# Four-layer graph network on batched node features, sparse path with dense fallback

A Trainium2 kernel in Tile, and a series of changes to it. Each change is traced through the code, then its result is given.

The sparse path ranks the nodes by degree, builds gather indices `idx` and masks `marks`, and then works through 64 units: four layers, two groups of eight graphs, eight node tiles. For each unit the rows of a DRAM table are gathered by indirect DMA from GPSIMD into four `"e"` buffers, and VectorE, ScalarE and TensorE form scores, exponentials and sums. Python generators (`tails`, `fronts`, `slow`) are stepped between the parts, so that projections, queries, index building and the two halves of the previous unit's tail fill the engine queues. Semaphores are generated from the tile accesses; slots of pools such as `ones_`, `twos` and `banks` and the written order under `tc.manual_schedule()` bound what may overlap. The sparse path also checks its sums against `LIMIT`, and a dense path that handles two graphs per trip of its loop is the second path.

## The inputs

The reference program's inputs, by name, type and shape:

~~~text
x: float32 [16, 1024, 128]
adj: int32 [1024, 1024]
L0_gnn_Wq: float32 [128, 128]
L0_gnn_Wk: float32 [128, 128]
L0_gnn_Wv: float32 [128, 128]
L0_gnn_Wo: float32 [128, 128]
L0_gnn_bo: float32 [128]
L0_gnn_ln1_g: float32 [128]
L0_gnn_ln1_b: float32 [128]
L0_gnn_W1: float32 [128, 256]
L0_gnn_b1: float32 [256]
L0_gnn_W2: float32 [256, 128]
L0_gnn_b2: float32 [128]
L0_gnn_ln2_g: float32 [128]
L0_gnn_ln2_b: float32 [128]
L1_gnn_W: float32 [128, 128]
L1_gnn_a_src: float32 [128]
L1_gnn_a_dst: float32 [128]
L1_gnn_ln_gamma: float32 [128]
L1_gnn_ln_beta: float32 [128]
L2_gnn_Wq: float32 [128, 128]
L2_gnn_Wk: float32 [128, 128]
L2_gnn_Wv: float32 [128, 128]
L2_gnn_Wo: float32 [128, 128]
L2_gnn_bo: float32 [128]
L2_gnn_ln1_g: float32 [128]
L2_gnn_ln1_b: float32 [128]
L2_gnn_W1: float32 [128, 256]
L2_gnn_b1: float32 [256]
L2_gnn_W2: float32 [256, 128]
L2_gnn_b2: float32 [128]
L2_gnn_ln2_g: float32 [128]
L2_gnn_ln2_b: float32 [128]
L3_gnn_Wq: float32 [128, 128]
L3_gnn_Wk: float32 [128, 128]
L3_gnn_Wv: float32 [128, 128]
L3_gnn_Wo: float32 [128, 128]
L3_gnn_bo: float32 [128]
L3_gnn_ln1_g: float32 [128]
L3_gnn_ln1_b: float32 [128]
L3_gnn_W1: float32 [128, 256]
L3_gnn_b1: float32 [256]
L3_gnn_W2: float32 [256, 128]
L3_gnn_b2: float32 [128]
L3_gnn_ln2_g: float32 [128]
L3_gnn_ln2_b: float32 [128]
~~~

## The kernel

This version passes the check below. Parts that the changes do not touch are left out, as marked.

~~~python
from contextlib import ExitStack
from itertools import islice
import numpy as np
import concourse.bacc as bacc
import concourse.bass as bass
import concourse.tile as tile
from concourse import mybir
from concourse._compat import with_exitstack
from concourse.hw_specs import get_activation_tables
from concourse.bass_utils import run_bass_kernel_spmd
from concourse.masks import make_identity
F32 = mybir.dt.float32
BF16 = mybir.dt.bfloat16
I32 = mybir.dt.int32
AF = mybir.ActivationFunctionType
ALU = mybir.AluOpType
PSUM = bass.MemoryType.PSUM
DRAM = bass.MemoryType.DRAM
P = 128
D = 128
H = 8
HD = 16
FF = 256
F = FF // P
EPS = 1e-5
SLOPE = 0.2
NEG = -(2.0**100)
FLOOR = -(2.0**99)
TINY = 1e-30
ATTN = ("Wq", "Wk", "Wv", "Wo", "bo", "ln1_g", "ln1_b", "W1", "b1", "W2", "b2", "ln2_g", "ln2_b")
GAT = ("W", "a_src", "a_dst", "ln_gamma", "ln_beta")
LAYERS = (("L0", ATTN), ("L1", GAT), ("L2", ATTN), ("L3", ATTN))
B = 16
N = 1024
T = N // P
GR = 2
G = B // GR
HF = 2
GH = G // HF
ROW = G * D
S = 4
J = P // 32
ROWS = (
# ... lines 44 to 48 left out
CAPS = (
# ... lines 50 to 52 left out
TOP = max(map(max, CAPS))
QUADS = TOP // S
MIX = J
def row_of(t, j):
    return ROWS[j][t]
SORTED_CAPS = [0] * (T * J)
MOVES = [0] * (T * J)
# ... lines 60 to 63 left out
COUNT = [[c // S for c in _caps] for _caps in CAPS]
QUARTERS = []
# ... lines 66 to 70 left out
SHARED = [sorted({j for j, _ in _q}) for _q in QUARTERS]
PIECES = []
# ... lines 73 to 76 left out
PLACE = {
    (_t, *_c): _n for _t in range(T) for _n, _c in enumerate(sum(PIECES[_t], []))
}
MOST = max(sum(map(len, _pieces)) for _pieces in PIECES)
MARK = {}
for _t in range(T):
    for _j in range(J):
        for _r in range(COUNT[_t][_j]):
            MARK[_t, _j, _r] = len(MARK)
    for _j in SHARED[_t]:
        MARK[_t, MIX, _j] = len(MARK)
def of_piece(v, piece):
    a, b = piece[0][0], piece[-1][0]
    if len(piece) == 2 and a == b:
        return v[:, a : a + 1].to_broadcast([v.shape[0], 2, v.shape[2]])
    return v[:, a : b + 1 : max(b - a, 1)]
STEPS = 13
GRAPH_STEPS = 7
LATE = (1, 1, 2, 2)
EDGES = 4
AHEAD = 4
LIMIT = 1e25
BOTH = list(get_activation_tables("gen3")).index("natural_log_exp_and_others")
def rows_of(v, n=P):
    return bass.AP(tensor=v.tensor, offset=v.offset, ap=[[0, n], [1, v.shape[0]]])
@with_exitstack
def sparse_path(ctx: ExitStack, tc: tile.TileContext, a: dict, out: bass.AP, flag):
    nc = tc.nc
    const = ctx.enter_context(tc.tile_pool(name="const", bufs=1))
    dram = ctx.enter_context(tc.tile_pool(name="dram", bufs=1, space=DRAM))
    banks = ctx.enter_context(tc.tile_pool(name="banks", bufs=4, space=PSUM))
    ybanks = ctx.enter_context(tc.tile_pool(name="ybanks", bufs=2, space=PSUM))
    accs = ctx.enter_context(tc.tile_pool(name="accs", bufs=1, space=PSUM))
    def bank(shape):
        return banks.tile(shape, F32, tag="ps", name="ps")
    ident = const.tile([P, P], F32, name="ident")
    make_identity(nc, ident)
    centre = const.tile([P, P], F32, name="centre")
    nc.vector.tensor_scalar(centre, ident, 1.0 / D, None, ALU.subtract)
    rep = const.tile([P, J, S, 32], F32, name="rep")
# ... lines 117 to 122 left out
    def rep_of(j, whole=False):
        q = slice(0, P) if whole else slice(32 * j, 32 * j + 32)
        return rep[q, j].rearrange("p s n -> p (s n)")
# ... lines 126 to 131 left out
    root = const.tile([P, 1], F32, name="root")
    nc.vector.memset(root, (EPS / D) ** 0.5)
    idx = const.tile([P, 2, T, J, QUADS], I32, name="idx")
    marks = const.tile([P, len(MARK), 32], F32, name="marks")
    nc.gpsimd.memset(marks, 0.0)
    places = const.tile([P, GR, T], I32, name="places")
    halves = const.tile([P, HF], I32, name="halves")
    bad = const.tile([P, T], F32, name="bad")
    seen = const.tile([P, 2, G * H], F32, name="seen")
    nc.gpsimd.memset(seen, 0.0)
    wts = ctx.enter_context(tc.tile_pool(name="wts", bufs=2))
    states = ctx.enter_context(tc.tile_pool(name="states", bufs=2))
    inputs = ctx.enter_context(tc.tile_pool(name="inputs", bufs=4))
    gathers = ctx.enter_context(tc.tile_pool(name="gathers", bufs=EDGES))
    reps = ctx.enter_context(tc.tile_pool(name="reps", bufs=2))
    ones_ = ctx.enter_context(tc.tile_pool(name="ones_", bufs=1))
    twos = ctx.enter_context(tc.tile_pool(name="twos", bufs=2))
    exps = ctx.enter_context(tc.tile_pool(name="exps", bufs=2))
    scratch = ctx.enter_context(ExitStack())
    s1 = scratch.enter_context(tc.tile_pool(name="s1", bufs=1))
    s3 = scratch.enter_context(tc.tile_pool(name="s3", bufs=3))
    def gather_buffer():
        return gathers.tile([P, max(4 * ROW, J * (ROW + G))], F32, tag="e", name="e")
    little = const.tile([P, T * TOP + 32 + 4 * J * QUADS], F32, name="little")
    at = [0]
    def some(*shape, dtype=F32):
        n = at[0]
        at[0] += int(np.prod(shape))
        t = little[:, n : at[0]]
        t = t if dtype == F32 else t.bitcast(dtype)
        return t.rearrange("p (j k) -> p j k", k=shape[-1])
    lists, mark32 = some(T, TOP), some(1, 32)
    val, used = some(J, QUADS), some(J, QUADS)
    val_i, part = some(J, QUADS, dtype=I32), some(J, QUADS, dtype=I32)
    def fetch_edges(fetch):
        edges = s3.tile([P, N], I32, tag="edges", name="edges")
        fetch(edges)
        return edges
    def graph(wide):
        def by_columns(t):
            return fetch_edges(
                lambda e: nc.sync.dma_start(e, a["adj"][t * P : (t + 1) * P, :])
            )
        ahead = [by_columns(t) for t in range(3)]
        yield 0
        iota, values, vs = wide[3][:, :N], wide[3][:, N : 2 * N], wide[3][:, 2 * N : 4 * N]
        junk = wide[1][:, :N]
        sel = wide[1][:T, N : 2 * N].rearrange("k (t n) -> k t n", n=P)
        nc.gpsimd.memset(wide[1], 0.0)
        whole = wide[1][:, 2 * N : 3 * N].bitcast(I32)
        nc.gpsimd.iota(whole, pattern=[[1, N]], base=0, channel_multiplier=0)
        cols_i = s1.tile([P, 2, T], I32, name="cols_i")
        nc.gpsimd.iota(cols_i[:, 0, :], pattern=[[0, T]], base=0, channel_multiplier=1)
        nc.gpsimd.iota(cols_i[:, 1, :], pattern=[[1, T]], base=0, channel_multiplier=0)
        nc.gpsimd.memset(lists, 0.0)
        for e in wide[3:] + wide[:1] + wide[2:3]:
            nc.gpsimd.memset(e, 0.0)
        caps = s1.tile([P, T + T * J], F32, name="caps")
        cols = s1.tile([P, 2, T], F32, name="cols")
        nid = s1.tile([P, T], F32, name="nid")
        three = s1.tile([P, T, 3], BF16, name="three")
        deg = s1.tile([P, T], F32, name="deg")
        for t in range(T):
            nc.vector.tensor_scalar(
                junk, ahead[t], 0.0, 0.0, ALU.not_equal, ALU.add, accum_out=deg[:, t : t + 1]
            )
            if t + 3 < T:
                ahead.append(by_columns(t + 3))
            if t == 4:
                nc.sync.dma_start(caps, a["caps"])
                nc.vector.tensor_copy(cols, cols_i)
                nc.vector.tensor_copy(iota, whole)
                nc.vector.scalar_tensor_tensor(
                    nid, cols[:, 1, :], float(P), cols[:, 0, :], ALU.mult, ALU.add
                )
                nc.vector.tensor_copy(
                    sel,
                    ident[:T, :T].rearrange("k (t o) -> k t o", o=1).to_broadcast([T, T, P]),
                )
                nc.vector.tensor_reduce(
                    mark32.rearrange("p o i -> p (o i)"),
                    ident.rearrange("p (s i) -> p i s", i=32),
                    mybir.AxisListType.X, ALU.add,
                )
                for k in range(2):
                    nc.vector.tensor_copy(three[:, :, k], cols[:, k, :])
            yield 1 + t // 4
        nc.vector.tensor_scalar(three[:, :, 2], deg, 255.0, None, ALU.min)
        def over_partitions(col):
            ps = bank([T, P])
            nc.tensor.transpose(ps, col, ident)
            turn = s1.tile([T, P], F32, tag="turn", name="turn")
            nc.vector.tensor_copy(turn, ps)
            dst = accs.tile([P, HF, GH * D], F32, tag="acc", name="acc")
            dst = dst.rearrange("p h d -> p (h d)")
            for t in range(T):
                nc.tensor.matmul(
                    dst[:, t * P : (t + 1) * P], sel[:, t, :], turn, start=True, stop=True
                )
            return dst
        key = s1.tile([P, T], F32, name="key")
        nc.vector.scalar_tensor_tensor(key, deg, float(N), nid, ALU.mult, ALU.subtract)
        keys = over_partitions(key)
        rank = s1.tile([P, T], F32, name="rank")
        for t in range(T):
            nc.vector.tensor_scalar(
                junk, keys, key[:, t : t + 1], 0.0, ALU.is_gt, ALU.add,
                accum_out=rank[:, t : t + 1],
            )
            yield 1
        rank_i = s1.tile([P, T], I32, name="rank_i")
        ranks = s1.tile([P, T], F32, name="ranks")
        nc.vector.tensor_copy(rank_i, rank)
        nc.vector.tensor_scalar(rank_i, rank_i, 5, None, ALU.logical_shift_right)
        nc.vector.tensor_copy(ranks, rank_i)
        which = junk[:, : T * T * J].rearrange("p (t k) -> p t k", t=T)
        nc.vector.tensor_tensor(
            which,
            ranks.rearrange("p (t o) -> p t o", o=1).to_broadcast([P, T, T * J]),
            iota[:, : T * J].rearrange("p (o k) -> p o k", o=1).to_broadcast([P, T, T * J]),
            ALU.is_equal,
# ... lines 253 to 258 left out
        where = s1.tile([P, T], F32, name="where")
        nc.vector.tensor_reduce(where, which, mybir.AxisListType.X, ALU.add)
        nc.vector.tensor_tensor(where, where, rank, ALU.add)
        pack = s1.tile([P, T], F32, name="pack")
        nc.vector.tensor_scalar(pack, nid, -1.0, float(2 * N * N + N), ALU.mult, ALU.add)
        nc.vector.scalar_tensor_tensor(pack, where, -2.0 * N, pack, ALU.mult, ALU.add)
        perm = s1.tile([P, T, N], BF16, name="perm")
        ids = bank([P, T, 3])
        for t in range(T):
            nc.vector.tensor_scalar(perm[:, t, :], iota, rank[:, t : t + 1], None, ALU.is_equal)
            for q in range(T):
# ... lines 270 to 275 left out
                nc.tensor.matmul(
                    ids[:, q, :], perm[:, t, q * P : (q + 1) * P], three[:, t, :],
                    start=False, stop=(t == T - 1 and q == T - 1),
                )
            if t == 0:
                spread = over_partitions(pack)
                nc.scalar.copy(values, spread)
            yield 0
        node = s1.tile([P, T], F32, name="node")
        sorted_ = s1.tile([P, T, 3], F32, name="sorted")
        nc.vector.tensor_copy(sorted_, ids)
        nc.vector.scalar_tensor_tensor(
            node, sorted_[:, :, 1], float(P), sorted_[:, :, 0], ALU.mult, ALU.add
        )
        node_i = s1.tile([P, T], I32, name="node_i")
        nc.vector.tensor_copy(node_i, node)
        ahead = []
        def by_position(q):
            return fetch_edges(lambda e: nc.gpsimd.indirect_dma_start(
                out=e, out_offset=None, in_=a["adj"][:, :],
                in_offset=bass.IndirectOffsetOnAxis(ap=node_i[:, q : q + 1], axis=0),
            ))
# ... lines 298 to 300 left out
        there = s1.tile([P, T], F32, name="there")
# ... lines 302 to 310 left out
        for h in range(HF):
            nc.vector.tensor_scalar(
                halves[:, h : h + 1], there[:, T - 1 :], float(GR * HF), float((GR - 1) * HF + h),
                ALU.mult, ALU.add,
            )
        low = s1.tile([P, T], F32, name="low")
# ... lines 317 to 319 left out
        yield 2
        for at, q in enumerate(order):
            v = vs[:, :N]
            nc.vector.scalar_tensor_tensor(v, ahead[at], 0.0, values, ALU.not_equal, ALU.mult)
            if at + 3 < T:
                ahead.append(by_position(order[at + 3]))
            top = -(-max(SORTED_CAPS[q * J : (q + 1) * J]) // 8) * 8
            for k in range(0, top, 8):
                nc.vector.max(lists[:, q, k : k + 8], v)
                if k + 8 < top:
                    last, v = v, vs[:, N:] if k % 16 == 0 else vs[:, :N]
                    nc.vector.match_replace(v, lists[:, q, k : k + 8], last, 0.0)
                yield 1
            if 0 < at < 5:
                yield ("load", "spread", "queries", "slots")[at - 1]
    def slots():
        def spread(q):
            ps = bank([P, J, TOP])
            for j in range(J):
                nc.tensor.matmul(
                    ps[:, j, :], rep_of(j, True), lists[:, row_of(q, j), :],
                    start=True, stop=True,
                )
            return ps
        for q in range(T):
            ps = spread(q)
            yield
            if q:
                yield
                yield
            for s in range(S):
                at = slice(32 * s, 32 * s + 32)
                nc.vector.tensor_copy(
                    val[at], ps[at].rearrange("p j (k s) -> p j k s", s=S)[:, :, :, s]
                )
            first = SHARED[q][0]
            to = COUNT[q][first]
            for s, (j, of) in enumerate(QUARTERS[q]):
                if j != first or of % S != s:
                    at = slice(32 * s, 32 * s + 32)
                    nc.vector.tensor_copy(
                        val[at, first, to : to + 1], ps[at, j, of : of + 1]
                    )
            def flat(v):
                return v.rearrange("p j k -> p (j k)")
            nc.vector.tensor_copy(flat(val_i), flat(val))
            for k, (by, op) in enumerate(
                ((2 * N - 1, ALU.bitwise_and), (11, ALU.logical_shift_right))
            ):
                nc.vector.tensor_scalar(flat(part), flat(val_i), by, None, op)
                nc.vector.tensor_scalar(
                    flat(idx[:, k, q]), flat(part), -1.0, float(N), ALU.mult, ALU.add
                )
            nc.vector.tensor_scalar(flat(used), flat(val), 0.0, None, ALU.is_gt)
            for j in range(J):
                c, n = MARK[q, j, 0], COUNT[q][j]
                nc.vector.tensor_tensor(
                    marks[:, c : c + n, :],
                    used[:, j, :n].rearrange("p (k o) -> p k o", o=1).to_broadcast([P, n, 32]),
                    mark32.to_broadcast([P, n, 32]),
                    ALU.mult,
                )
            for s, (j, _) in enumerate(QUARTERS[q]):
                at = slice(32 * s, 32 * s + 32)
                nc.vector.tensor_tensor(
                    marks[at, MARK[q, MIX, j], :],
                    used[at, first, to : to + 1].to_broadcast([32, 32]),
                    mark32[at, 0, :],
                    ALU.mult,
                )
            yield
    w = {}
    def centred(t, width):
        m = wts.tile([P, width // D], F32, tag=f"mean{width // D}", name="mean")
        rows = t.rearrange("p (f d) -> p f d", d=D)
        nc.vector.tensor_reduce(m, rows, mybir.AxisListType.X, ALU.add)
        nc.vector.tensor_scalar(m, m, 1.0 / D, None, ALU.mult)
        nc.vector.tensor_tensor(
            rows, rows, m.rearrange("p (f o) -> p f o", o=1).to_broadcast([P, width // D, D]),
            ALU.subtract,
        )
    def load_weights(layer):
        t = wts.tile([P, 2 * D], F32, tag="Wkv", name="Wkv")
        nc.sync.dma_start(t[:, :D], a[f"{layer}_gnn_Wk"])
        nc.sync.dma_start(t[:, D:], a[f"{layer}_gnn_Wv"])
        w[layer, "Wkv"] = t
        yield
        for name in ATTN:
            src = a[f"{layer}_gnn_{name}"]
            if name in ("Wq", "Wo", "W1"):
                t = wts.tile([P, src.shape[1]], F32, tag=name, name=name)
                nc.sync.dma_start(t, src)
            elif name == "W2":
                t = wts.tile([P, F, D], F32, tag=name, name=name)
                nc.sync.dma_start(t, src.rearrange("(f p) d -> p f d", p=P))
            elif name == "b1":
                t = wts.tile([P, F], F32, tag=name, name=name)
                with nc.allow_non_contiguous_dma(reason="a bias, once"):
                    nc.sync.dma_start(t, src.rearrange("(f p) -> p f", p=P))
            elif name.startswith("ln") or name in ("b2", "bo"):
                t = wts.tile([P, 1], F32, tag=name, name=name)
                nc.sync.dma_start(t, src.rearrange("(p o) -> p o", o=1))
            else:
                continue
            w[layer, name] = t
        yield
        centred(w[layer, "Wo"], D)
        centred(w[layer, "W2"].rearrange("p f d -> p (f d)"), F * D)
        ps = bank([P, F])
        for f in range(F):
            nc.tensor.matmul(
                ps[:, f : f + 1], w[layer, "W1"][:, f * P : (f + 1) * P], w[layer, "b2"],
                start=True, stop=True,
            )
        yield
        nc.vector.tensor_tensor(w[layer, "b1"], w[layer, "b1"], ps, ALU.subtract)
        nc.vector.tensor_tensor(w[layer, "ln1_b"], w[layer, "ln1_b"], w[layer, "b2"], ALU.add)
    wg = const.tile([P, D + 2], F32, name="wg")
    def load_graph_weights():
        for name in GAT[3:]:
            t = const.tile([P, 1], F32, name=name)
# ... lines 441 to 443 left out
        ends = const.tile([P, 2], F32, name="ends")
# ... lines 445 to 452 left out
        wgT = wts.tile([P, P], F32, tag="Wo", name="wgT")
# ... lines 454 to 460 left out
    for l, (_, names) in enumerate(LAYERS):
        for g in range(GR):
            width = 2 * ROW if names is ATTN else ROW + G
            tables[l, g] = dram.tile([N, width], F32, name=f"table{l}{g}")
    kept = {
        (l, g): dram.tile([T, P, HF, GH * P], F32, name=f"kept{l}{g}")
# ... lines 467 to 470 left out
    def project(l, g, t, h, x, kv=None):
# ... lines 472 to 474 left out
        if LAYERS[l][1] is ATTN:
            if kv is None:
                kv = twos.tile([P, 2, GH, D], F32, tag="kv", name="kv")
# ... lines 478 to 494 left out
        kv = twos.tile([P, GH * D + GH], F32, tag="kv", name="kv")
        if h == 0:
            srcs[g, t] = const.tile([P, G], F32, name=f"src{g}{t}")
# ... lines 498 to 515 left out
    def normed(y, dve=False):
        z = twos.tile([P, GH, D], F32, tag="o", name="z")
        total = smalls.tile([P, GH], F32, tag="total", name="total")
        if dve:
            nc.vector.tensor_copy(z, y)
            nc.vector.tensor_tensor(z, z, y, ALU.mult)
            nc.vector.tensor_reduce(total, z, mybir.AxisListType.X, ALU.add)
            nc.vector.tensor_scalar(total, total, 1.0 / D, EPS, ALU.mult, ALU.add)
        else:
            for i in range(GH):
                nc.scalar.activation(
                    z[:, i, :], y[:, i, :], AF.Square, scale=D**-0.5, bias=root,
                    accum_out=total[:, i : i + 1],
                )
        yield
        rstd = smalls.tile([P, GH], F32, tag="rstd", name="rstd")
        nc.scalar.activation(rstd, total, AF.Ln)
        nc.scalar.activation(rstd, rstd, AF.Exp, scale=-0.5)
        if dve:
            nc.vector.tensor_tensor(
                z, y,
                rstd.rearrange("p (g o) -> p g o", o=1).to_broadcast([P, GH, D]), ALU.mult,
            )
            return z
        for i in range(GH):
            nc.scalar.activation(z[:, i, :], y[:, i, :], AF.Copy, scale=rstd[:, i : i + 1])
        return z
    def turned(z, dst, gain=None, shift=None, dve=False):
        ps = bank([P, GH, P])
        for i in range(GH):
            nc.tensor.transpose(ps[:, i, :], z[:, i, :], ident)
        if dve and gain is None:
            nc.vector.tensor_copy(dst, ps)
        elif dve:
            nc.vector.tensor_scalar(dst, ps, gain, shift, ALU.mult, ALU.add)
        elif gain is None:
            nc.scalar.copy(dst, ps)
        else:
            nc.scalar.activation(dst, ps, AF.Identity, bias=shift, scale=gain)
    def over_graphs(v):
        return v.rearrange("p (o d) -> p o d", o=1).to_broadcast([P, GH, D])
    leaving = {}
    def finish(l, g, t, h, z, gain, shift, dve=False):
        if l + 1 < len(LAYERS):
            wanted[0] = True
            while held[0]:
                advance(slow)
            wanted[0] = False
            busy[0] += 1
            xn = states.tile([P, GH, P], F32, tag="xT", name="xT")
            turned(z, xn, gain, shift)
            yield "free"
            yield from project(l + 1, g, t, h, xn)
            busy[0] -= 1
            return
        xn = states.tile([P, GH, P], F32, tag="xT", name="xT")
        turned(z, xn, gain, shift, dve)
        yield
        if h == 0:
            leaving[g, t] = twos.tile([P, HF, GH, D], F32, tag="kv", name="outs")
        o = leaving[g, t]
        turned(xn, o[:, h], dve=dve)
        yield
        yield
        if (l, g, t) == units[-1]:
            nc.gpsimd.indirect_dma_start(
                out=out.rearrange("n (k c) -> (n k) c", k=GR * HF),
                out_offset=bass.IndirectOffsetOnAxis(ap=halves[:, h : h + 1], axis=0),
                in_=o[:, h].rearrange("p g d -> p (g d)"), in_offset=None,
            )
        elif h + 1 == HF:
            nc.gpsimd.indirect_dma_start(
                out=out.rearrange("n (k c) -> (n k) c", k=GR),
                out_offset=bass.IndirectOffsetOnAxis(ap=places[:, g, t : t + 1], axis=0),
                in_=o.rearrange("p h g d -> p (h g d)"), in_offset=None,
            )
    def hidden():
        return ones_.tile([P, F * GH * P], F32, tag="f1", name="f1")
    def queries_of_shared():
        return ones_.tile([P, ROW], F32, tag="qx", name="qx")
    def attention_tail(l, g, t, h, o):
        layer = LAYERS[l][0]
        p = {n: w[layer, n] for n in ATTN if (layer, n) in w}
        xt = xs[l, g, t][:, h]
        last = (l, g, t) == units[-1]
        dve = last and h > 0
        for _ in range(0 if last else h):
            yield
        oT = twos.tile([P, GH, P], F32, tag="oT", name="oT")
        turned(o, oT, dve=dve)
        if dve:
            nc.vector.tensor_scalar(xt, xt, p["bo"], None, ALU.add)
        else:
            nc.scalar.activation(xt, xt, AF.Identity, bias=p["bo"])
        yield
        ps = ybanks.tile([P, GH, D], F32, tag="yps", name="yps")
# ... lines 612 to 617 left out
        x1 = twos.tile([P, GH, P], F32, tag="oT", name="x1")
# ... lines 619 to 621 left out
        for f in range(F):
# ... lines 623 to 631 left out
            else:
                nc.scalar.activation(f1[:, f, :], ps, AF.Relu, bias=p["b1"][:, f : f + 1])
        yield
        ps = ybanks.tile([P, GH, D], F32, tag="yps", name="yps")
# ... lines 636 to 642 left out
        yield
# ... lines 644 to 646 left out
    def graph_tail(l, g, t, h, o):
        for _ in range(h):
            yield
        ps = ybanks.tile([P, GH, D], F32, tag="yps", name="yps")
# ... lines 651 to 662 left out
    def natural(g, t, h, rows, kv=None):
        xn = states.tile([P, GH, P], F32, tag="xT", name="xT")
        turned(rows, xn)
        yield
        yield from project(0, g, t, h, xn, kv)
    def columns(g, h, n=1):
        at = (g * HF + h) * GH * D
        return slice(at, at + n * GH * D)
    busy, held, wanted = [0], [False], [False]
    def at_leisure(g):
        def fetch(k):
            rows = ones_.tile([P, GH, D], F32, tag=("xg", "xh")[k % 2], name="xg")
            if k < T * HF:
                nc.sync.dma_start(
                    rows.rearrange("p g d -> p (g d)"),
                    a["x"][k // HF * P : (k // HF + 1) * P, columns(g, k % HF)],
                )
            return rows
        ahead = [fetch(0), fetch(1)]
        yield
        for k in range(T * HF):
            steps = natural(g, k // HF, k % HF, ahead.pop(0))
            held[0] = True
            next(steps)
            ahead.append(fetch(k + 2))
            yield
            yield from steps
            held[0] = False
            if wanted[0]:
                yield
    def at_once(g):
        spare = reps.tile([P, J, ROW], F32, tag="qr", name="spare")
        def fetch(t):
            if t < T:
                nc.sync.dma_start(
                    spare[:, t % J, :], a["x"][t * P : (t + 1) * P, columns(g, 0, HF)]
                )
# ... lines 700 to 702 left out
        for t in range(T):
# ... lines 704 to 706 left out
            for h in range(HF):
                kv = None
                if h:
                    kv = (hidden, queries_of_shared)[t % 2]()
                    kv = kv.rearrange("p (c g d) -> p c g d", c=2, d=D)
                both.append(natural(g, t, h, rows[:, h], kv))
            while both:
                advance(both)
                yield
    def exponents():
        return exps.tile([P, MOST * G * H], F32, tag="ex", name="ex")
    units = [(l, g, t) for l in range(len(LAYERS)) for g in range(GR) for t in range(T)]
    parts = []
    for u, (l, g, t) in enumerate(units):
        todo = list(PIECES[t])
        while todo:
            some = [todo.pop(0)]
            if LAYERS[l][1] is GAT and todo and sum(map(len, some + todo[:1])) <= J:
                some.append(todo.pop(0))
            parts.append((u, some))
    es, prs, exs, qs, qx, ofs, accums = {}, {}, {}, {}, {}, {}, {}
    def is_attention(u):
        return LAYERS[units[u][0]][1] is ATTN
    def loaded(u):
# ... lines 731 to 733 left out
        xs[units[u]] = inputs.tile([P, HF, GH, P], F32, tag="x", name="x")
# ... lines 735 to 752 left out
    def queries(u):
        l, g, t = units[u]
        if not is_attention(u):
# ... lines 756 to 763 left out
            ofs[u] = smalls.tile([P, J + 1, G], F32, tag="of", name="of")
            nc.scalar.copy(ofs[u], ps)
            return
        qs[u] = reps.tile([P, J, ROW], F32, tag="qr", name="qr")
        for h in range(HF):
            q = ones_.tile([P, GH * D], F32, tag="q", name="q")
# ... lines 770 to 778 left out
            for j in range(J):
                ps = bank([P, GH * D])
                nc.tensor.matmul(ps, rep_of(j), q[32 * j : 32 * j + 32], start=True, stop=True)
                pss.append(ps)
            for j in range(J):
                nc.scalar.copy(qs[u][:, j, h * GH * D : (h + 1) * GH * D], pss[j])
            yield
    def shared(u):
        qx[u] = queries_of_shared()
        of = [j for j, _ in QUARTERS[units[u][2]]]
        for j in sorted(set(of)):
            at = slice(32 * of.index(j), 32 * (S - of[::-1].index(j)))
            if of[: S].count(j) * 32 == at.stop - at.start:
                nc.sync.dma_start(qx[u][at], qs[u][at, j, :])
                continue
            for s in range(S):
                if of[s] == j:
                    at = slice(32 * s, 32 * s + 32)
                    nc.sync.dma_start(qx[u][at], qs[u][at, j, :])
    def gathered(i):
        if i >= len(parts):
            return
        u, pieces = parts[i]
        if u == T:
            while slow:
                while busy[0] and not held[0]:
                    advance(tails)
                advance(slow)
        l, g, t = units[u]
        width = tables[l, g].shape[1]
        many = 2 if is_attention(u) else J
        e = gather_buffer()
        es[i] = e[:, : many * width].rearrange("p (k c) -> p k c", k=many)
        for k, (j, r) in enumerate(sum(pieces, [])):
            if j == MIX:
                j, r = SHARED[t][0], COUNT[t][SHARED[t][0]]
            nc.gpsimd.indirect_dma_start(
                out=es[i][:, k, :], out_offset=None, in_=tables[l, g][:, :],
                in_offset=bass.IndirectOffsetOnAxis(
                    ap=idx[:, min(l, 1), t, j, r : r + 1], axis=0
                ),
                bounds_check=N - 1, oob_is_err=False,
            )
    def products(i):
        u, (piece,) = parts[i]
        n = len(piece)
        prs[i] = [prods.tile([P, 2, ROW], F32, tag="pr", name="pr")]
        nc.vector.tensor_tensor(
            prs[i][0][:, :n, :], es[i][:, :n, :ROW],
            qx[u].rearrange("p (o c) -> p o c", o=1) if (MIX, 0) in piece
            else of_piece(qs[u], piece),
            ALU.mult,
        )
    def exs_of(i):
        u, pieces = parts[i]
        t = units[u][2]
        c, n = PLACE[(t, *pieces[0][0])], sum(map(len, pieces))
        return exs[u][:, c : c + n, :], n
    def exponentials(i):
# ... lines 838 to 840 left out
        sc = smalls.tile([P, es[i].shape[1], G * heads], F32, tag="sc", name="sc")
# ... lines 842 to 862 left out
    def weighted(i, k0):
# ... lines 864 to 869 left out
        if not is_attention(u):
            prs.setdefault(i, []).append(prods.tile([P, 2, ROW], F32, tag="pr", name="pr"))
# ... lines 872 to 889 left out
    def summed(i):
# ... lines 891 to 897 left out
        if u not in accums:
            accums[u] = accs.tile([P, HF, GH * D], F32, tag="acc", name="acc")
# ... lines 900 to 910 left out
    def divided(u):
# ... lines 912 to 916 left out
        both = smalls.tile([P, 2, G * heads], F32, tag="both", name="both")
        yield
        nc.vector.reciprocal(both[:, 1, :], den)
        for h in range(HF):
            o = twos.tile([P, GH, D], F32, tag="o", name="o")
            nc.vector.tensor_tensor(
# ... lines 923 to 925 left out
                .rearrange("p (a o) -> p a o", o=1)
                .to_broadcast([P, GH * heads, d]),
                ALU.mult,
            )
            tails.append((attention_tail if heads > 1 else graph_tail)(l, g, t, h, o))
        nc.scalar.copy(both[:, 0, :], den)
        yield
        n = G * heads
        nc.gpsimd.tensor_tensor(seen[:, :, :n], seen[:, :, :n], both, ALU.add)
    tails = []
    fronts = []
    loads = []
    slow = []
    free = []
    def advance(gens):
        for gen in list(gens):
            got = next(gen, "end")
            if got == "end":
                gens.remove(gen)
            elif got == "free":
                free.append(gen)
    pace = [0.0, 0.0]
    def idle():
        return slow if held[0] or not busy[0] else []
    def others():
        pace[0] += pace[1]
        while pace[0] >= 1.0:
            advance(tails)
            pace[0] -= 1.0
        while True:
            gens = fronts or loads or idle()
            if not gens:
                break
            got = next(gens[0], "end")
            if got == "end":
                gens.pop(0)
                continue
            if got == "idle":
                advance(idle())
            break
        for _ in range(eager[0]):
            advance(idle())
    eager = [1]
    with tc.manual_schedule():
        wide = [gather_buffer() for _ in range(EDGES)]
        setup, entry, weights = graph(wide), at_once(0), load_weights("L0")
        next(setup)
        next(weights)
        next(entry)
        more = [weights, load_graph_weights()]
        rest = slots()
# ... lines 977 to 996 left out
        prods = ctx.enter_context(tc.tile_pool(name="prods", bufs=4))
        smalls = ctx.enter_context(tc.tile_pool(name="smalls", bufs=3))
        slow.append(at_leisure(1))
        second = loaded(1)
        next(second)
        for i in range(AHEAD - 1):
            gathered(i)
        nc.gpsimd.memset(wide[3], 0.0)
        gathered(AHEAD - 1)
        fronts.extend([islice(rest, 4), second] + more)
        closing, sizes = None, ()
        begun = 0
        for i in range(len(parts) + 2):
            here = i < len(parts)
            u = parts[i][0] if here else len(units)
            if here:
                l = units[u][0]
                eager[0] = 1 if u < 2 else 0
                if i and parts[i - 1][0] != u:
                    begun = i
                    if u < T - 1:
                        fronts.append(islice(rest, 4))
                    if l + 1 < len(LAYERS) and LAYERS[l + 1][1] is ATTN:
                        if units[u][1:] == (0, 1):
                            more = load_weights(LAYERS[l + 1][0])
                            next(more)
                            next(more)
                        if units[u][1:] == (0, 4):
                            fronts.append(more)
                if is_attention(u):
                    products(i)
# ... lines 1028 to 1047 left out
            if 0 < i <= len(parts):
# ... lines 1049 to 1053 left out
                for _ in sizes:
                    pass
            if closing is not None and here:
                while any(gen not in free for gen in tails):
                    advance(tails)
                next(closing)
                sizes, closing = closing, None
                passes = 3 if is_attention(u) else 4
                steps = STEPS if is_attention(done) else GRAPH_STEPS
                steps -= LATE[units[done][0]]
                pace[:] = 0.0, steps / (passes * sum(part[0] == u for part in parts) - 1)
            others()
            if i + 1 >= len(parts) or parts[i + 1][0] != u:
                while fronts:
                    advance(fronts)
        while tails:
            advance(tails)
        for _ in closing:
            pass
        while tails:
            advance(tails)
    fine = smalls.tile([P, 2, G * H], F32, tag="both", name="fine")
    nc.vector.tensor_scalar(fine, seen, LIMIT, None, ALU.is_lt)
    counts = const.tile([P, 3], F32, name="counts")
    nc.vector.tensor_reduce(counts[:, 0:1], fine, mybir.AxisListType.XY, ALU.min)
# ... lines 1079 to 1081 left out
    one = const.tile([P, 1], F32, name="one")
# ... lines 1083 to 1087 left out
def dense_path(ctx: ExitStack, tc: tile.TileContext, a: dict, out: bass.AP):
# ... lines 1089 to 1092 left out
    HS = 32
    G = 2
    J = H // G
    W = 512
    NW = N // W
    TW = W // P
    assert NW == 2
    const = ctx.enter_context(tc.tile_pool(name="const", bufs=1))
    two = ctx.enter_context(tc.tile_pool(name="two", bufs=2))
    nodes = ctx.enter_context(tc.tile_pool(name="nodes", bufs=4))
    one = ctx.enter_context(tc.tile_pool(name="one", bufs=1))
    probs = ctx.enter_context(tc.tile_pool(name="probs", bufs=4))
    small = ctx.enter_context(tc.tile_pool(name="small", bufs=4))
    big = ctx.enter_context(tc.tile_pool(name="big", bufs=3, space=PSUM))
    sm = ctx.enter_context(tc.tile_pool(name="sm", bufs=2, space=PSUM))
    def bank(shape, dtype=F32):
        return sm.tile(shape, dtype, tag="sm", name="ps")
    def rows(v, n=P):
        return bass.AP(tensor=v.tensor, offset=v.offset, ap=[[0, n], [1, v.shape[0]]])
    def over_nodes(t):
        return t.rearrange("p (o d) -> p o d", o=1).to_broadcast([P, T, D])
    ident = const.tile([P, P], F32, name="ident")
    make_identity(nc, ident)
    identb = const.tile([P, P], BF16, name="identb")
    nc.vector.tensor_copy(identb, ident)
    behind = const.tile([P, 1], F32, name="behind")
# ... lines 1119 to 1121 left out
    power = const.tile([P, T], F32, name="power")
    nc.vector.memset(power, -0.5)
    tops, vals = [], []
    for i in range(2):
        t = const.tile([P, T, G, P], F32, name=f"top{i}")
        nc.gpsimd.memset(t, 0.0)
        tops.append(t)
        v = const.tile([P, T, H, HS], F32, name=f"val{i}")
# ... lines 1130 to 1132 left out
    mask = const.tile([P, T, N], BF16, name="mask")
    maskT = const.tile([P, T, N], BF16, name="maskT")
    for t in range(T):
        edges = probs.tile([P, N], I32, tag="p", name="edges")
# ... lines 1137 to 1144 left out
    for layer, names in LAYERS:
        for name in names:
            src = a[f"{layer}_gnn_{name}"]
            tag = f"{layer}{name}"
            if name in ("Wq", "Wk"):
                t = const.tile([P, G, J, HS], F32, name=tag)
# ... lines 1151 to 1156 left out
            elif name in ("Wv", "Wo", "W", "W1"):
                t = const.tile([P, src.shape[1]], F32, name=tag)
                nc.sync.dma_start(t, src)
            elif name == "W2":
                t = const.tile([P, F, D], F32, name=tag)
                nc.sync.dma_start(t, src.rearrange("(f p) d -> p f d", p=P))
            elif name == "b1":
                t = const.tile([P, F], F32, name=tag)
                with nc.allow_non_contiguous_dma(reason="a bias, once"):
                    nc.sync.dma_start(t, src.rearrange("(f p) -> p f", p=P))
            elif name == "a_src":
                t = const.tile([P, 1], F32, name=tag)
                nc.sync.dma_start(t, src.rearrange("(p o) -> p o", o=1))
            elif name == "a_dst":
                c = const.tile([P, 1], F32, name=tag + "c")
                nc.sync.dma_start(c, src.rearrange("(p o) -> p o", o=1))
                t = const.tile([P, P], F32, name=tag)
                nc.vector.tensor_copy(t, c.to_broadcast([P, P]))
            else:
                t = const.tile([P, D], F32, name=tag)
                nc.sync.dma_start(t, rows(src))
            w[layer, name] = t
    def transposed(src, dst):
        for i in range(NW):
            ps = bank([P, TW, P])
            for k in range(TW):
                nc.tensor.transpose(ps[:, k, :], src[:, i * TW + k, :], ident)
            nc.scalar.copy(dst[:, i * W : (i + 1) * W], ps.rearrange("p k n -> p (k n)"))
    def layer_norm(y, gain, shift, dst):
        mv = small.tile([P, T, 2], F32, tag="mv", name="mv")
        for t in range(T):
            st = small.tile([P, 6], F32, tag="st", name="st")
            nc.vector.bn_stats(st, y[:, t, :])
            nc.vector.bn_aggr(mv[:, t, :], st)
        rstd = small.tile([P, T], F32, tag="rstd", name="rstd")
# ... lines 1192 to 1199 left out
    def attention(p, xr, i):
        top, val = tops[i % 2], vals[i % 2]
        xT = one.tile([P, N], F32, tag="xT", name="xT")
        transposed(xr, xT)
        xb = one.tile([P, T, D], F32, tag="xb", name="xb")
        nc.gpsimd.tensor_tensor(xb, xr, over_nodes(p["bo"]), ALU.add)
        q = two.tile([P, G, N], F32, tag="q", name="q")
        k = two.tile([P, G, N], F32, tag="k", name="k")
# ... lines 1208 to 1231 left out
        for t in range(T):
            for g in range(G):
                so_far = small.tile([P, J], F32, tag="so_far", name="so_far")
                for c in range(NW):
                    cols = slice(c * W, (c + 1) * W)
                    s = [big.tile([P, 2, W], F32, tag="big", name="s") for _ in range(J // 2)]
# ... lines 1238 to 1261 left out
        o = one.tile([P, T, D], F32, tag="o", name="o")
        for g in range(G):
            for c in range(NW):
# ... lines 1265 to 1267 left out
                def scores(t):
                    s = [big.tile([P, 2, W], F32, tag="big", name="s") for _ in range(J // 2)]
# ... lines 1270 to 1279 left out
                    for half in range(J // 2):
                        e[t, half] = probs.tile([P, 2, W], F32, tag="p", name="e")
# ... lines 1282 to 1291 left out
                sums = two.tile([P, W], F32, tag="sums", name="sums")
# ... lines 1293 to 1298 left out
                rec = small.tile([P, TW, J, 1], F32, tag="rec", name="rec")
# ... lines 1300 to 1308 left out
        oT = one.tile([P, N], F32, tag="oT", name="oT")
        transposed(o, oT)
        y = one.tile([P, T, D], F32, tag="y", name="y")
# ... lines 1312 to 1321 left out
        x1 = one.tile([P, T, D], F32, tag="oT", name="x1")
        layer_norm(y, p["ln1_g"], p["ln1_b"], x1)
        x1T = one.tile([P, N], F32, tag="x1T", name="x1T")
        transposed(x1, x1T)
        nc.gpsimd.tensor_tensor(x1, x1, over_nodes(p["b2"]), ALU.add)
        f1 = one.tile([P, F, N], F32, tag="f1", name="f1")
# ... lines 1328 to 1335 left out
        y = one.tile([P, T, D], F32, tag="y", name="y")
# ... lines 1337 to 1348 left out
        xn = nodes.tile([P, T, D], F32, tag="x", name="x")
        layer_norm(y, p["ln2_g"], p["ln2_b"], xn)
        return xn
    def graph_attention(p, xr, i):
        xT = one.tile([P, N], F32, tag="xT", name="xT")
        transposed(xr, xT)
        h = one.tile([P, T, D], F32, tag="o", name="h")
        hT = one.tile([P, N], F32, tag="oT", name="hT")
        to = one.tile([P, N], F32, tag="x1T", name="to")
# ... lines 1358 to 1377 left out
        of = small.tile([P, T], F32, tag="of", name="of")
        nc.vector.tensor_copy(of, ps)
        y = one.tile([P, T, D], F32, tag="y", name="y")
        for t in range(T):
            s = probs.tile([P, N], F32, tag="p", name="s")
            nc.scalar.activation(s, to, AF.Identity, bias=of[:, t : t + 1])
            nc.vector.scalar_tensor_tensor(s, s, SLOPE, s, ALU.mult, ALU.max)
            m = small.tile([P, 1], F32, tag="m", name="m")
# ... lines 1386 to 1389 left out
            neg = small.tile([P, 1], F32, tag="neg", name="neg")
            nc.vector.tensor_scalar(neg, m, -1.0, None, ALU.mult)
            total = small.tile([P, 1], F32, tag="total", name="total")
            e = probs.tile([P, N], F32, tag="p", name="e")
            nc.scalar.activation(e, s, AF.Exp, bias=neg, accum_out=total)
            eT = two.tile([P, T, P], F32, tag="eT", name="eT")
# ... lines 1396 to 1404 left out
            rec = small.tile([P, 1], F32, tag="rec1", name="rec")
# ... lines 1406 to 1411 left out
        xn = nodes.tile([P, T, D], F32, tag="x", name="x")
        layer_norm(y, p["ln_gamma"], p["ln_beta"], xn)
        return xn
    with tc.For_i(0, B, 2) as b0:
        xr = []
        for b in range(2):
            t = nodes.tile([P, T, D], F32, tag="x", name="x")
# ... lines 1419 to 1432 left out
def kernel(**inputs):
    nc = bacc.Bacc("TRN2", target_bir_lowering=False, num_devices=1, dynamic_dma_scratch_size=8192)
    arrays, aps = {}, {}
    def given(name, v):
        v = np.ascontiguousarray(v)
        arrays[f"in_{name}"] = v
        aps[name] = nc.dram_tensor(
            f"in_{name}", v.shape, mybir.dt.from_np(v.dtype), kind="ExternalInput"
        ).ap()
# ... lines 1442 to 1447 left out
    out = nc.dram_tensor("out", [N, B * D], F32, kind="ExternalOutput").ap()
    with tile.TileContext(nc) as tc:
        with tc.tile_pool(name="last", bufs=1) as last:
            flag = last.tile([1, 1], I32, name="flag")
# ... lines 1452 to 1458 left out
~~~

## The check

Each version is built for the chip and then run in the instruction-level simulator with its race detector on. The run must end, and the outputs must be finite and agree with the reference within bounds. A version can fail by a data race (a PSUM bank conflict among them), a semaphore race, a deadlock, NaN or inf, wrong values, a read of memory that it has not written, or a refusal by the build. The simulator fills memory that was never written with NaN and refuses most reads of bytes that still belong to an earlier tile. Tile gives a tile its slot at its first write; tiles of one tag take their slots in the order in which the code first writes them, while other ready work may be reordered; a deadlock over slots is found when the kernel is built.

## Change 1, to the kernel above

This one passes the check and is taken as given; some later changes start from it.

~~~diff
--- before.py
+++ after.py
@@ -531,6 +531,7 @@
         rstd = smalls.tile([P, GH], F32, tag="rstd", name="rstd")
         nc.scalar.activation(rstd, total, AF.Ln)
         nc.scalar.activation(rstd, rstd, AF.Exp, scale=-0.5)
+        yield
         if dve:
             nc.vector.tensor_tensor(
                 z, y,
@@ -599,10 +600,9 @@
         xt = xs[l, g, t][:, h]
         last = (l, g, t) == units[-1]
         dve = last and h > 0
-        for _ in range(0 if last else h):
-            yield
         oT = twos.tile([P, GH, P], F32, tag="oT", name="oT")
         turned(o, oT, dve=dve)
+        yield
         if dve:
             nc.vector.tensor_scalar(xt, xt, p["bo"], None, ALU.add)
         else:
@@ -631,7 +631,7 @@
                 )
             else:
                 nc.scalar.activation(f1[:, f, :], ps, AF.Relu, bias=p["b1"][:, f : f + 1])
-        yield
+            yield
         ps = ybanks.tile([P, GH, D], F32, tag="yps", name="yps")
         for i in range(GH):
             for f in range(F):
@@ -640,7 +640,8 @@
                     start=(f == 0), stop=False,
                 )
             nc.tensor.matmul(ps[:, i, :], x1[:, i, :], centre, start=False, stop=True)
-        yield
+            if i % 2:
+                yield
         z = yield from normed(ps, dve)
         yield
         yield from finish(l, g, t, h, z, p["ln2_g"], p["ln2_b"], dve)
@@ -713,6 +714,9 @@
             while both:
                 advance(both)
                 yield
+    PLAN = (
+        "aaq", "abbq", "abq", "aabq", "abbq", "aabq", "aabbq", "abbq", "aabq", "abbq", "abq", "abq", "abq", "bq", "q",
+    )
     def exponents():
         return exps.tile([P, MOST * G * H], F32, tag="ex", name="ex")
     units = [(l, g, t) for l in range(len(LAYERS)) for g in range(GR) for t in range(T)]
@@ -782,7 +786,8 @@
                 pss.append(ps)
             for j in range(J):
                 nc.scalar.copy(qs[u][:, j, h * GH * D : (h + 1) * GH * D], pss[j])
-            yield
+                if j % 2:
+                    yield
     def shared(u):
         qx[u] = queries_of_shared()
         of = [j for j, _ in QUARTERS[units[u][2]]]
@@ -928,6 +933,7 @@
                 ALU.mult,
             )
             tails.append((attention_tail if heads > 1 else graph_tail)(l, g, t, h, o))
+            half_of[tails[-1]] = h
         nc.scalar.copy(both[:, 0, :], den)
         yield
         n = G * heads
@@ -945,13 +951,41 @@
             elif got == "free":
                 free.append(gen)
     pace = [0.0, 0.0]
+    opening = [None]
+    half_of = {}
+    def step(gen, gens):
+        got = next(gen, "end")
+        if got == "end":
+            gens.remove(gen)
+        elif got == "free":
+            free.append(gen)
+    def planned():
+        n = opening[0]
+        opening[0] += 1
+        for c in PLAN[n] if n < len(PLAN) else "abq":
+            if c == "q":
+                aside()
+                continue
+            for gen in tails:
+                if half_of[gen] == "ab".index(c):
+                    step(gen, tails)
+                    break
     def idle():
         return slow if held[0] or not busy[0] else []
     def others():
+        if opening[0] is not None:
+            planned()
+            for _ in range(eager[0]):
+                advance(idle())
+            return
         pace[0] += pace[1]
         while pace[0] >= 1.0:
             advance(tails)
             pace[0] -= 1.0
+        aside()
+        for _ in range(eager[0]):
+            advance(idle())
+    def aside():
         while True:
             gens = fronts or loads or idle()
             if not gens:
@@ -963,8 +997,6 @@
             if got == "idle":
                 advance(idle())
             break
-        for _ in range(eager[0]):
-            advance(idle())
     eager = [1]
     with tc.manual_schedule():
         wide = [gather_buffer() for _ in range(EDGES)]
@@ -1062,6 +1094,7 @@
                 steps = STEPS if is_attention(done) else GRAPH_STEPS
                 steps -= LATE[units[done][0]]
                 pace[:] = 0.0, steps / (passes * sum(part[0] == u for part in parts) - 1)
+                opening[0] = 0 if is_attention(done) else None
             others()
             if i + 1 >= len(parts) or parts[i + 1][0] != u:
                 while fronts:
~~~

## Change 2, to the kernel above

This one passes the check and is taken as given; a later change starts from it.

~~~diff
--- before.py
+++ after.py
@@ -90,6 +90,7 @@
     if len(piece) == 2 and a == b:
         return v[:, a : a + 1].to_broadcast([v.shape[0], 2, v.shape[2]])
     return v[:, a : b + 1 : max(b - a, 1)]
+SIGNS = 3
 STEPS = 13
 GRAPH_STEPS = 7
 LATE = (1, 1, 2, 2)
@@ -168,24 +169,19 @@
         fetch(edges)
         return edges
     def graph(wide):
-        def by_columns(t):
-            return fetch_edges(
-                lambda e: nc.sync.dma_start(e, a["adj"][t * P : (t + 1) * P, :])
-            )
-        ahead = [by_columns(t) for t in range(3)]
+        held = [wide[k][:, m * N : (m + 1) * N].bitcast(I32) for k in (0, 2) for m in range(T // 2)]
+        for t in range(T):
+            nc.sync.dma_start(held[t], a["adj"][t * P : (t + 1) * P, :])
         yield 0
         iota, values, vs = wide[3][:, :N], wide[3][:, N : 2 * N], wide[3][:, 2 * N : 4 * N]
-        junk = wide[1][:, :N]
-        sel = wide[1][:T, N : 2 * N].rearrange("k (t n) -> k t n", n=P)
-        nc.gpsimd.memset(wide[1], 0.0)
+        junk, other = wide[1][:, :N], wide[1][:, N : 2 * N]
         whole = wide[1][:, 2 * N : 3 * N].bitcast(I32)
         nc.gpsimd.iota(whole, pattern=[[1, N]], base=0, channel_multiplier=0)
         cols_i = s1.tile([P, 2, T], I32, name="cols_i")
         nc.gpsimd.iota(cols_i[:, 0, :], pattern=[[0, T]], base=0, channel_multiplier=1)
         nc.gpsimd.iota(cols_i[:, 1, :], pattern=[[1, T]], base=0, channel_multiplier=0)
         nc.gpsimd.memset(lists, 0.0)
-        for e in wide[3:] + wide[:1] + wide[2:3]:
-            nc.gpsimd.memset(e, 0.0)
+        nc.gpsimd.memset(wide[1][:, 3 * N :], 0.0)
         caps = s1.tile([P, T + T * J], F32, name="caps")
         cols = s1.tile([P, 2, T], F32, name="cols")
         nid = s1.tile([P, T], F32, name="nid")
@@ -193,21 +189,15 @@
         deg = s1.tile([P, T], F32, name="deg")
         for t in range(T):
             nc.vector.tensor_scalar(
-                junk, ahead[t], 0.0, 0.0, ALU.not_equal, ALU.add, accum_out=deg[:, t : t + 1]
-            )
-            if t + 3 < T:
-                ahead.append(by_columns(t + 3))
-            if t == 4:
+                junk, held[t], 0.0, 0.0, ALU.not_equal, ALU.add, accum_out=deg[:, t : t + 1]
+            )
+            if t == 0:
                 nc.sync.dma_start(caps, a["caps"])
                 nc.vector.tensor_copy(cols, cols_i)
                 nc.vector.tensor_copy(iota, whole)
                 nc.vector.scalar_tensor_tensor(
                     nid, cols[:, 1, :], float(P), cols[:, 0, :], ALU.mult, ALU.add
                 )
-                nc.vector.tensor_copy(
-                    sel,
-                    ident[:T, :T].rearrange("k (t o) -> k t o", o=1).to_broadcast([T, T, P]),
-                )
                 nc.vector.tensor_reduce(
                     mark32.rearrange("p o i -> p (o i)"),
                     ident.rearrange("p (s i) -> p i s", i=32),
@@ -215,18 +205,15 @@
                 )
                 for k in range(2):
                     nc.vector.tensor_copy(three[:, :, k], cols[:, k, :])
-            yield 1 + t // 4
+            yield 0
         nc.vector.tensor_scalar(three[:, :, 2], deg, 255.0, None, ALU.min)
         def over_partitions(col):
-            ps = bank([T, P])
-            nc.tensor.transpose(ps, col, ident)
-            turn = s1.tile([T, P], F32, tag="turn", name="turn")
-            nc.vector.tensor_copy(turn, ps)
             dst = accs.tile([P, HF, GH * D], F32, tag="acc", name="acc")
             dst = dst.rearrange("p h d -> p (h d)")
             for t in range(T):
                 nc.tensor.matmul(
-                    dst[:, t * P : (t + 1) * P], sel[:, t, :], turn, start=True, stop=True
+                    dst[:, t * P : (t + 1) * P], col[:, t : t + 1].to_broadcast([P, P]), ident,
+                    start=True, stop=True,
                 )
             return dst
         key = s1.tile([P, T], F32, name="key")
@@ -280,7 +267,7 @@
             if t == 0:
                 spread = over_partitions(pack)
                 nc.scalar.copy(values, spread)
-            yield 0
+            yield t % 2
         node = s1.tile([P, T], F32, name="node")
         sorted_ = s1.tile([P, T, 3], F32, name="sorted")
         nc.vector.tensor_copy(sorted_, ids)
@@ -317,7 +304,7 @@
         nc.vector.tensor_tensor(bad, sorted_[:, :, 2], caps[:, :T], ALU.is_gt)
         nc.vector.tensor_scalar(low, sorted_[:, :, 2], 1.0, None, ALU.is_lt)
         nc.vector.tensor_tensor(bad, bad, low, ALU.add)
-        yield 2
+        yield 6
         for at, q in enumerate(order):
             v = vs[:, :N]
             nc.vector.scalar_tensor_tensor(v, ahead[at], 0.0, values, ALU.not_equal, ALU.mult)
@@ -329,7 +316,7 @@
                 if k + 8 < top:
                     last, v = v, vs[:, N:] if k % 16 == 0 else vs[:, :N]
                     nc.vector.match_replace(v, lists[:, q, k : k + 8], last, 0.0)
-                yield 1
+                yield 3
             if 0 < at < 5:
                 yield ("load", "spread", "queries", "slots")[at - 1]
     def slots():
@@ -345,6 +332,7 @@
             ps = spread(q)
             yield
             if q:
+                yield
                 yield
                 yield
             for s in range(S):
@@ -1003,7 +991,7 @@
             gathered(i)
         nc.gpsimd.memset(wide[3], 0.0)
         gathered(AHEAD - 1)
-        fronts.extend([islice(rest, 4), second] + more)
+        fronts.extend([islice(rest, 5), second] + more)
         closing, sizes = None, ()
         begun = 0
         for i in range(len(parts) + 2):
@@ -1015,7 +1003,7 @@
                 if i and parts[i - 1][0] != u:
                     begun = i
                     if u < T - 1:
-                        fronts.append(islice(rest, 4))
+                        fronts.append(islice(rest, 5))
                     if l + 1 < len(LAYERS) and LAYERS[l + 1][1] is ATTN:
                         if units[u][1:] == (0, 1):
                             more = load_weights(LAYERS[l + 1][0])
~~~

## Change 3, on top of change 1

~~~diff
--- before.py
+++ after.py
@@ -959,10 +959,10 @@
             gens.remove(gen)
         elif got == "free":
             free.append(gen)
-    def planned():
+    def planned(beyond="abq"):
         n = opening[0]
         opening[0] += 1
-        for c in PLAN[n] if n < len(PLAN) else "abq":
+        for c in PLAN[n] if n < len(PLAN) else beyond:
             if c == "q":
                 aside()
                 continue
@@ -1094,7 +1094,7 @@
                 steps = STEPS if is_attention(done) else GRAPH_STEPS
                 steps -= LATE[units[done][0]]
                 pace[:] = 0.0, steps / (passes * sum(part[0] == u for part in parts) - 1)
-                opening[0] = 0 if is_attention(done) else None
+                opening[0] = 0 if is_attention(done) and is_attention(u) else None
             others()
             if i + 1 >= len(parts) or parts[i + 1][0] != u:
                 while fronts:
~~~

The change starts `PLAN` only when both `done` and `u` are attention units, and gives `planned` an argument `beyond` with the old default. Two things are to be checked: whether attention tails stepped by `advance(tails)` write half 1's `f1` only after half 0's matmuls reading it are issued, and whether both halves' `"oT"` and `"yps"` tiles find released slots when stepped together.

`units` holds 16 units a layer, so when attention unit 15 is `done`, `u` is 16, in the `GAT` layer. `opening[0]` becomes `None`, and `others` steps the tails with `advance(tails)`. `divided` appends both tails in one `for h in range(HF):`, and the version it starts from has no stagger, so each round gives half 0 one step, then half 1 one step.

`for f in range(F):` has two trips, with a `yield` after each `AF.Relu`. One round issues half 0's Relu into `f1[:, 0, :]`, then half 1's first Relu; half 0's second Relu comes a round later. Tag `"f1"` has 1 slot, which half 0 keeps until its matmuls have read both trips. They need the second Relu, which stands behind half 1's on ScalarE, a strict FIFO by the Trainium skill (PSUM — Partial Sum Buffer). Half 1's Relu waits for the slot, and the circle is closed.

`"oT"` and `"yps"` have `bufs=2`, one slot for each half; the stop is at `f1`.

Verdict: it deadlocks.

Result: the version deadlocked.

~~~text
DeadlockException: Deadlock detected!
Tile f1_6925 (needed by I-6928, InstActivation from kernel.py::633) is waiting for a slot of tag 'f1' (without tag= or offset=, a tile's tag is its name) of pool 'ones_' (bufs=1); all of that tag's slots are held by f1_6921.
Tile e_7140 (needed by I-7143, InstDMACopy from kernel.py::820) is waiting for a slot of tag 'e' (without tag= or offset=, a tile's tag is its name) of pool 'gathers' (bufs=4); all of that tag's slots are held by e_6762, e_6844, e_6931, e_7038.
If the tiles on a line above must be live at the same time, raise bufs= for their tag or give some of them another tag.
  line 1482, in kernel: with tile.TileContext(nc) as tc:
~~~

## Change 4, on top of change 1

~~~diff
--- before.py
+++ after.py
@@ -959,10 +959,10 @@
             gens.remove(gen)
         elif got == "free":
             free.append(gen)
-    def planned():
+    def planned(beyond="abq"):
         n = opening[0]
         opening[0] += 1
-        for c in PLAN[n] if n < len(PLAN) else "abq":
+        for c in PLAN[n] if n < len(PLAN) else beyond:
             if c == "q":
                 aside()
                 continue
@@ -1094,7 +1094,6 @@
                 steps = STEPS if is_attention(done) else GRAPH_STEPS
                 steps -= LATE[units[done][0]]
                 pace[:] = 0.0, steps / (passes * sum(part[0] == u for part in parts) - 1)
-                opening[0] = 0 if is_attention(done) else None
             others()
             if i + 1 >= len(parts) or parts[i + 1][0] != u:
                 while fronts:
~~~

The change removes the assignment to `opening[0]`, so `others` steps all tails by `pace` and `advance(tails)`, and gives `planned` an argument `beyond`. Two things are to be checked: whether half 1 first writes the single-buffered `f1` after half 0's last matmul reading it is issued, and whether the banks that both tails take between the yields of `queries` are free of uncopied `pss` tiles.

`opening = [None]` now keeps its value, so `others` never calls `planned`. Once the tails of unit 0 are appended, half 0 before half 1, every `advance(tails)` gives each of them one step. At `for f in range(F):` a round issues half 0's Relu for `f = 0`, then half 1's Relu for `f = 0`; half 0's Relu for `f = 1` follows in the next round.

Half 0's `f1` fills the 1 slot of its tag until the matmuls over both `f` have read it. These wait for the Relu of `f = 1`. That Relu is queued behind half 1's on ScalarE, which the Trainium skill (PSUM — Partial Sum Buffer) calls a strict FIFO, and half 1's Relu waits for the slot. None of the three can move.

`queries` fills 4 banks; at its `yield` after `j = 1`, `pss[2]` and `pss[3]` hold 2. `turned` takes one of the others and reads it out in the same step, so the banks close no circle themselves; they only fill up behind the stopped ScalarE.

Verdict: it deadlocks.

Result: the version deadlocked.

~~~text
DeadlockException: Deadlock detected!
Tile f1_1568 (needed by I-1571, InstActivation from kernel.py::633) is waiting for a slot of tag 'f1' (without tag= or offset=, a tile's tag is its name) of pool 'ones_' (bufs=1); all of that tag's slots are held by f1_1564.
Tile ps_1589 (needed by I-1590, InstMatmult from kernel.py::339) is waiting for a slot of tag 'ps' (without tag= or offset=, a tile's tag is its name) of pool 'banks' (bufs=4); all of that tag's slots are held by ps_1569, ps_1573, ps_1583, ps_1586.
Tile e_1706 (needed by I-1709, InstDMACopy from kernel.py::820) is waiting for a slot of tag 'e' (without tag= or offset=, a tile's tag is its name) of pool 'gathers' (bufs=4); all of that tag's slots are held by e_1384, e_1479, e_1557, e_1613.
[cut]
~~~

## Change 5, on top of change 2

~~~diff
--- before.py
+++ after.py
@@ -220,12 +220,24 @@
         nc.vector.scalar_tensor_tensor(key, deg, float(N), nid, ALU.mult, ALU.subtract)
         keys = over_partitions(key)
         rank = s1.tile([P, T], F32, name="rank")
-        for t in range(T):
+        ahead_of = s1.tile([P, T], F32, name="ahead_of")
+        nc.vector.tensor_scalar(ahead_of, key, -1.0, None, ALU.mult)
+        nc.gpsimd.memset(wide[0], 0.0)
+        for t in range(T - SIGNS, T):
+            nc.scalar.activation(
+                other, keys, AF.Sign, bias=ahead_of[:, t : t + 1], accum_out=rank[:, t : t + 1]
+            )
+        nc.scalar.copy(wide[2], seen[:, 0, :1].to_broadcast(list(wide[2].shape)))
+        for t in range(T - SIGNS):
             nc.vector.tensor_scalar(
                 junk, keys, key[:, t : t + 1], 0.0, ALU.is_gt, ALU.add,
                 accum_out=rank[:, t : t + 1],
             )
             yield 1
+        yield 2
+        nc.vector.tensor_scalar(
+            rank[:, T - SIGNS :], rank[:, T - SIGNS :], 0.5, (N - 1) / 2, ALU.mult, ALU.add
+        )
         rank_i = s1.tile([P, T], I32, name="rank_i")
         ranks = s1.tile([P, T], F32, name="ranks")
         nc.vector.tensor_copy(rank_i, rank)
~~~

The change computes the last `SIGNS` columns of `rank` from accumulated `AF.Sign` activations, rescales them, and clears `wide[0]` and `wide[2]` in between. Two things are to be checked: whether `AF.Sign` is served by the active table set and its sum is exactly twice the rank minus `N - 1`, and whether `wide[0]` and `wide[2]` are overwritten only after every `deg` read of `held`.

`key` is `deg * N - nid`, an integer of at most 2^20 in size, different for each of the 1024 nodes. With `bias=ahead_of[:, t : t + 1]` the argument of `AF.Sign` is a difference of two keys, exact in fp32. The Trainium skill (ScalarE: Activation LUTs) lists sign beside relu and abs at 1 ULP and has a compiler pass load the set that an activation needs. With r larger keys, one equal and 1023 - r smaller, the sum is 2r - 1023; times 0.5 plus 511.5 it is r. Columns 5 to 7 come this way and 0 to 4 from `is_gt`, so all 8 are written.

The `held` views lie in `wide[0]` and `wide[2]`. Their eight `deg` reads are written above `key`; the memset and the `nc.scalar.copy` come below it, so the generated write-after-read waits hold both back. The copy's source `seen` was set to 0.0. Later rows arrive through `by_position` in `edges` tiles, and `iota`, `values`, `vs` and `other` lie in `wide[3]` and `wide[1]`, so nothing needed is lost.

Verdict: it passes the check.

Result: the version passed the check.

## Change 6, on top of change 5

~~~diff
--- before.py
+++ after.py
@@ -1003,7 +1003,7 @@
             gathered(i)
         nc.gpsimd.memset(wide[3], 0.0)
         gathered(AHEAD - 1)
-        fronts.extend([islice(rest, 5), second] + more)
+        fronts.extend([islice(rest, 4), second] + more)
         closing, sizes = None, ()
         begun = 0
         for i in range(len(parts) + 2):
@@ -1011,11 +1011,10 @@
             u = parts[i][0] if here else len(units)
             if here:
                 l = units[u][0]
-                eager[0] = 1 if u < 2 else 0
                 if i and parts[i - 1][0] != u:
                     begun = i
                     if u < T - 1:
-                        fronts.append(islice(rest, 5))
+                        fronts.append(islice(rest, 4))
                     if l + 1 < len(LAYERS) and LAYERS[l + 1][1] is ATTN:
                         if units[u][1:] == (0, 1):
                             more = load_weights(LAYERS[l + 1][0])
~~~

The change advances `rest` by four steps per unit instead of five and leaves `eager[0]` at 1 for all units. Two things are to be checked: whether `slots` has written `idx` and `marks` for every `t` before the gathers and sums that read them are issued, and whether the extra `advance(idle())` calls keep `at_leisure` within the `"ps"` and `"xT"` slots shared with the tails.

In the version it starts from, `slots` yields twice for `q = 0` and five times for each later `q`: once after `spread(q)`, three times under `if q:`, and once after `idx` and `marks` are written. `graph` asks for the two steps of `q = 0` by `"spread"` and `"slots"`. The first `islice(rest, 4)` then covers `spread(1)` and three bare yields. `while fronts:` empties it at the end of unit 0, with the step that writes `idx[:, k, 1]` still to come.

At unit 1's first part another `islice(rest, 4)` is appended, but `products(i)` reads `es[i]` before `others()` steps any front, so `gathered(i)` has already been issued. Its offsets are `idx[:, min(l, 1), t, j, r : r + 1]` with `t = 1`: a read ahead of the write. Seven slices give 28 steps where `q = 1` to 7 need 35.

`eager[0]` stays 1, yet `idle()` returns `slow` only while `held[0]` or not `busy[0]`, and `finish` drains `held[0]` before taking `"xT"`. The unwritten indices are met first.

Verdict: it reads memory that it has not written, or goes out of bounds.

Result: the version read memory that it had not written, or went out of bounds.

~~~text
RuntimeError: Attempt to read data for sbuf tensor idx_89 (id: 11) accessed memory that's uninitialized
~~~
